# A change to a kernel

A Trainium2 kernel in Tile. Each change is traced through the code before it is run; then its result is given, and at the end why.

## The kernel

This version passes the check below. Lines that stand in the diff are not repeated here, as marked.

~~~python
import math
from contextlib import ExitStack
import concourse.bass as bass
import concourse.tile as tile
from concourse import mybir
from concourse.masks import make_identity
from concourse._compat import with_exitstack
F32 = mybir.dt.float32
AF = mybir.ActivationFunctionType
ALU = mybir.AluOpType
AX = mybir.AxisListType
P = 128
LN_EPS = 1e-05
DEN_EPS = 1e-06
GATE_MIN = 0.25
def bcast(ap, n):
    shape = list(ap.shape)
    return ap.unsqueeze(len(shape)).to_broadcast(shape + [n])
@with_exitstack
def kernel_body(
    ctx: ExitStack,
    tc: tile.TileContext,
    query: bass.AP,
    wqk: bass.AP,
    wv: bass.AP,
    wo: bass.AP,
    router_w: bass.AP,
    router_b: bass.AP,
    w1: bass.AP,
    w3: bass.AP,
    w2: bass.AP,
    c0: bass.AP,
    wmod0: bass.AP,
    wqkvw: bass.AP,
    wout: bass.AP,
    Wr: bass.AP,
    br: bass.AP,
    W1: bass.AP,
    W2: bass.AP,
    c1: bass.AP,
    wmod1: bass.AP,
    out: bass.AP,
):
    nc = tc.nc
    B, S, D = query.shape
    E0, _, F = w1.shape
    E1 = W1.shape[0]
    H = wqk.shape[1] // 2
    DH = wv.shape[1] // H
    KD = D // P
    NT = S // P
    NF = F // P
    HB = B // 2
    NG = 4
    GW = D // NG
    HD = 4
    NH1 = D // NG // HD
    RB = S // NH1
# ... lines 59 to 67 stand in the diff
        return psum.tile([P, D], F32, tag="o", name=name, bufs=2)
    def ps_m(shape, name):
        return psum.tile(shape, F32, tag="m", name=name, bufs=2)
    x = [xpool.tile([P, NT, D], F32, tag=f"x{b}", name=f"x{b}") for b in range(B)]
    nc.sync.dma_start(x[0], query[0].rearrange("(t p) d -> p t d", p=P))
    ident = const.tile([P, P], F32, name="ident")
    make_identity(nc, ident)
    ones = const.tile([P, P], F32, name="ones")
    nc.gpsimd.memset(ones, 1.0)
    tri = const.tile([P, P], F32, name="tri")
    nc.gpsimd.affine_select(
# ... lines 79 to 95 stand in the diff
    nc.sync.dma_start(Wr_sb, Wr.rearrange("(k p) e -> p k e", p=P))
    rb_sb = const.tile([P, E0], F32, name="rb_sb")
# ... lines 98 to 105 stand in the diff
            nc.sync.dma_start(cT, c.rearrange("(k p) b -> p k b", p=P))
            wm = mp.tile([P, KD, 6 * D], F32, tag="wm", name=f"wm{l}")
# ... lines 108 to 209 stand in the diff
        wv_sb = ap.tile([P, KD, H * DH], F32, tag="wv", name="wv_sb", bufs=1)
        nc.sync.dma_start(wv_sb, wv.rearrange("(k p) n -> p k n", p=P))
        NJ = H * DH // P
        wo_sb = ap.tile([P, NJ, D], F32, tag="wo", name="wo_sb", bufs=1)
        nc.sync.dma_start(wo_sb, wo.rearrange("(j p) d -> p j d", p=P))
        for b in range(1, B):
            nc.sync.dma_start(x[b], query[b].rearrange("(t p) d -> p t d", p=P))
# ... lines 217 to 224 stand in the diff
                    nc.tensor.matmul(
                        pq[:, t, :], hT[:, k, t * P : (t + 1) * P], wqk_sb[:, k, :],
                        start=(k == 0), stop=(k == KD - 1),
                    )
            th = ap.tile([P, NT, 2 * H], F32, tag="th", name=f"th{b}")
            nc.scalar.activation(th, pq, AF.Tanh)
            cs = ap.tile([P, NT, 2, 2 * H], F32, tag="cs", name=f"cs{b}")
            nc.scalar.activation(cs[:, :, 0, :], th, AF.Sin, bias=halfpi, scale=math.pi / 4)
            nc.scalar.activation(cs[:, :, 1, :], th, AF.Sin, scale=math.pi / 4)
            pd = ps_m([P, NT, 2, H], f"pd{b}")
            for t in range(NT):
                for u in range(t + 1):
                    nc.tensor.matmul(
                        pd[:, t], tri if u == t else ones, cs[:, u, :, H:],
                        start=(u == 0), stop=(u == t),
                    )
            ab = ap.tile([P, NT, 2, H], F32, tag="ab", name=f"ab{b}")
            rd = ap.tile([P, NT, H], F32, tag="rd", name=f"rd{b}")
            for i in range(2):
                nc.vector.tensor_mul(ab[:, :, i, :], cs[:, :, i, :H], pd[:, :, i, :])
            nc.vector.tensor_add(rd, ab[:, :, 0, :], ab[:, :, 1, :])
            nc.vector.tensor_scalar(rd, rd, DEN_EPS, None, ALU.add)
            nc.vector.reciprocal(rd, rd)
            for i in range(2):
                nc.vector.tensor_mul(ab[:, :, i, :], cs[:, :, i, :H], rd)
            carry = {}
            for t in range(NT):
                hdT = ap.tile([P, NJ, P], F32, tag="hdT", name=f"hdT{b}_{t}")
                for g in range(H // HG):
                    pv = ps_h(f"pv{b}_{t}_{g}")
                    for k in range(KD):
                        nc.tensor.matmul(
                            pv, hT[:, k, t * P : (t + 1) * P], wv_sb[:, k, g * 512 : (g + 1) * 512],
                            start=(k == 0), stop=(k == KD - 1),
                        )
                    kv = ap.tile([P, 2, HG, DH], F32, tag="kv", name=f"kv{b}_{t}_{g}", bufs=5)
                    for i in range(2):
                        nc.vector.tensor_mul(
                            kv[:, i],
                            pv.rearrange("p (h e) -> p h e", h=HG),
                            bcast(cs[:, t, i, H + g * HG : H + (g + 1) * HG], DH),
                        )
                    hd = []
                    for i in range(2):
                        pc = ps_h(f"pc{b}_{t}_{g}_{i}")
                        if t > 0:
                            nc.tensor.matmul(
                                pc, ones, carry[g][:, i].rearrange("p h e -> p (h e)"),
                                start=True, stop=False,
                            )
                        nc.tensor.matmul(
                            pc, tri, kv[:, i].rearrange("p h e -> p (h e)"),
                            start=(t == 0), stop=True,
                        )
                        hi = ap.tile([P, HG, DH], F32, tag=f"hd{i}", name=f"hd{b}_{t}_{g}_{i}")
                        nc.vector.tensor_mul(
                            hi,
                            pc.rearrange("p (h e) -> p h e", h=HG),
                            bcast(ab[:, t, i, g * HG : (g + 1) * HG], DH),
                        )
                        hd.append(hi)
                    if t == 0:
                        carry[g] = kv
                    elif t < NT - 1:
                        sums = ap.tile([P, 2, HG, DH], F32, tag="sums", name=f"sums{b}_{t}_{g}", bufs=4)
                        nc.gpsimd.tensor_tensor(sums, carry[g], kv, ALU.add)
                        carry[g] = sums
                    nc.vector.tensor_add(hd[0], hd[0], hd[1])
                    heads = hd[0].rearrange("p h e -> p (h e)")
                    pt = ps_m([P, 4, P], f"pht{b}_{t}_{g}")
                    for j in range(4):
                        nc.tensor.transpose(pt[:, j, :], heads[:, j * P : (j + 1) * P], ident)
                    nc.scalar.copy(hdT[:, 4 * g : 4 * g + 4, :], pt)
                po = ps_o(f"poa{b}_{t}")
                for j in range(NJ):
                    nc.tensor.matmul(
                        po, hdT[:, j, :], wo_sb[:, j, :], start=(j == 0), stop=(j == NJ - 1),
# ... lines 302 to 409 stand in the diff
        wq_sb.rearrange("p k i w c -> p k (i w c)"), wqkvw.rearrange("(k p) n -> p k n", p=P)
    )
    wout_sb = ap1.tile([P, KD, D], F32, tag="wout", name="wout_sb", bufs=1)
    nc.sync.dma_start(wout_sb, wout.rearrange("(k p) d -> p k d", p=P))
    GH = NH1 // 2
# ... lines 415 to 423 stand in the diff
            for gh in range(2):
                nm = f"{half}_{i}_{gh}"
                q = ap1.tile([P, NH1, NG * CW], F32, tag="q", name=f"q{nm}")
                for hb in range(NH1 // 4):
                    pq = ps_m([P, 4, NG, CW], f"pqk{nm}_{hb}")
                    for hh in range(4):
                        h = hb * 4 + hh
                        for k in range(KD):
                            nc.tensor.matmul(
                                pq[:, hh],
                                hT[:, k, h].rearrange("p b r -> p (b r)"),
                                wq_sb[:, k, i, :, gh * CW : (gh + 1) * CW],
                                start=(k == 0),
                                stop=(k == KD - 1),
                            )
                    nc.scalar.copy(
                        q[:, hb * 4 : hb * 4 + 4, :], pq.rearrange("p h w c -> p h (w c)")
                    )
                qv = q.rearrange("p h (w g d) -> p w d g h", w=NG, d=HD)
                full = [P, GC, NH1, NH1]
                for gc in range(GH // GC):
                    gs = slice(gc * GC, (gc + 1) * GC)
                    nm2 = f"{nm}_{gc}"
                    s = ap1.tile(full, F32, tag="s", name=f"s{nm2}")
                    for d in range(HD):
                        dst = s
                        if d:
                            dst = ap1.tile(full, F32, tag="pr", name=f"pr{nm2}_{d}")
                        nc.vector.tensor_tensor(
                            dst,
                            bcast(qv[:, 0, d, gs, :], NH1),
                            qv[:, 1, d, gs, :].unsqueeze(2).to_broadcast(full),
                            ALU.mult,
                        )
                        yield
                        if d:
                            nc.vector.tensor_add(s, s, dst)
                            yield
                    m = ap1.tile([P, GC, NH1], F32, tag="mx", name=f"mx{nm2}")
                    nc.vector.tensor_reduce(m, s, AX.X, ALU.max)
                    yield
                    nc.vector.tensor_tensor(s, s, bcast(m, NH1), ALU.subtract)
                    yield
                    nc.scalar.activation(s, s, AF.Exp, scale=HD ** -0.5)
                    nc.vector.tensor_reduce(m, s, AX.X, ALU.add)
                    nc.vector.reciprocal(m, m)
                    yield
                    g0 = gh * GH + gc * GC
                    oc = o[:, :, g0 * HD : (g0 + GC) * HD]
                    ov = oc.rearrange("p h (g d) -> p g d h", d=HD)
                    for d in range(HD):
                        pr = ap1.tile(full, F32, tag="pr", name=f"pv{nm2}_{d}")
                        nc.vector.tensor_tensor(
                            pr, s, qv[:, 2, d, gs, :].unsqueeze(2).to_broadcast(full), ALU.mult
                        )
                        yield
                        nc.vector.tensor_reduce(ov[:, :, d, :], pr, AX.X, ALU.add)
                        yield
                    o4 = oc.rearrange("p h (g d) -> p h g d", d=HD)
                    nc.vector.tensor_tensor(o4, o4, bcast(m.rearrange("p g h -> p h g"), HD), ALU.mult)
                    w0 = 3 * CW + gc * GC * HD
                    nc.vector.tensor_mul(oc, oc, q[:, :, w0 : w0 + GC * HD])
                    yield
            owT = ap1.tile([P, KD, HB, NH1, RQ], F32, tag="owT", name=f"owT{half}_{i}", bufs=4)
            for hb in range(NH1 // 4):
                pt = ps_m([GW, 4, P], f"pot{half}_{i}_{hb}")
                for hh in range(4):
                    nc.tensor.transpose(pt[:, hh, :], o[:, hb * 4 + hh, :], ident)
                pv = pt.rearrange("c h (b r u) -> c u b h r", b=HB, u=NG)
                for u in range(NG):
                    nc.scalar.copy(
                        owT[(u % 2) * GW : (u % 2 + 1) * GW, u // 2, :, hb * 4 : hb * 4 + 4, :],
                        pv[:, u],
                    )
                yield
            owTs.append(owT)
# ... lines 500 to 506 stand in the diff
                    nc.tensor.matmul(
                        po, owTs[i][:, k, t].rearrange("p h r -> p (h r)"), wout_sb[:, k, :],
# ... lines 509 to 533 stand in the diff
    import concourse.tile as _tile
    from concourse import mybir as _mybir
    from concourse.bass_utils import run_bass_kernel_spmd as _run
    a = {k: _np.asarray(v) for k, v in inputs.items()}
    H, D, DH = a["L0_attn_W_V"].shape
    ins = {
        "query": a["L0_attn_query"],
        "wqk": _np.concatenate([a["L0_attn_W_Q"][:, :, 0].T, a["L0_attn_W_K"][:, :, 0].T], axis=1),
        "wv": a["L0_attn_W_V"].transpose(1, 0, 2).reshape(D, H * DH),
        "wo": a["L0_attn_W_O"].transpose(2, 1, 0).reshape(H * DH, D),
        "router_w": a["L0_ffn_router_w"],
        "router_b": a["L0_ffn_router_b"],
        "w1": a["L0_ffn_w1"],
        "w3": a["L0_ffn_w3"],
        "w2": a["L0_ffn_w2"],
        "c0": a["L0_c"].T,
        "wmod0": a["L0_wmod"],
        "wqkvw": a["L1_attn_w_qkvw"],
        "wout": a["L1_attn_w_out"],
        "Wr": a["L1_ffn_Wr"],
        "br": a["L1_ffn_br"],
        "W1": a["L1_ffn_W1"],
        "W2": a["L1_ffn_W2"],
        "c1": a["L1_c"].T,
        "wmod1": a["L1_wmod"],
    }
    nc = _bacc.Bacc("TRN2", target_bir_lowering=False, num_devices=1)
    arrays, args = {}, []
    for name, v in ins.items():
        v = _np.ascontiguousarray(v)
        arrays[f"in_{name}_dram"] = v
        args.append(
            nc.dram_tensor(f"in_{name}_dram", v.shape, _mybir.dt.from_np(v.dtype), kind="ExternalInput").ap()
        )
    shape = a["L0_attn_query"].shape
    args.append(nc.dram_tensor("out_0_dram", shape, F32, kind="ExternalOutput").ap())
    with _tile.TileContext(nc) as tc:
        kernel_body(tc, *args)
    r = _run(nc, [arrays], core_ids=[0])
    return r.results[0]["out_0_dram"]
~~~

## The check

Each version is built for the chip and then run in the instruction-level simulator with its race detector on. The run must end, and the outputs must be finite and agree with the reference within bounds. A version can fail by a data race, a semaphore race, a deadlock, NaN or inf, wrong values, a read of memory that it has not written, or a refusal by the build. The simulator fills memory that was never written with NaN and refuses most reads of bytes that still belong to an earlier tile. Tile gives a tile its slot at its first write; tiles of one tag take their slots in the order in which the code first writes them, while other ready work may be reordered; a deadlock over slots is found when the kernel is built.

## Change 1, to the kernel above

~~~diff
--- before.py
+++ after.py
@@ -59,9 +59,10 @@
     RQ = RB // NG
     const = ctx.enter_context(tc.tile_pool(name="const", bufs=1))
     xpool = ctx.enter_context(tc.tile_pool(name="x", bufs=1))
-    wpool = ctx.enter_context(tc.tile_pool(name="w", bufs=4))
+    wpool = ctx.enter_context(tc.tile_pool(name="w", bufs=5))
     wk = ctx.enter_context(tc.tile_pool(name="wk", bufs=2))
     psum = ctx.enter_context(tc.tile_pool(name="psum", bufs=2, space=bass.MemoryType.PSUM))
+    dram = ctx.enter_context(tc.tile_pool(name="dram", bufs=1, space=bass.MemoryType.DRAM))
     def ps_h(name):
         return psum.tile([P, 512], F32, tag="h", name=name, bufs=4)
     def ps_o(name):
@@ -79,17 +80,25 @@
         out=tri, in_=ones, pattern=[[1, P]], compare_op=ALU.is_ge, fill=0.0,
         base=0, channel_multiplier=-1,
     )
-    sel = const.tile([B, B, P], F32, name="sel")
-    nc.gpsimd.memset(sel, 1.0)
-    nc.gpsimd.affine_select(
-        out=sel, in_=sel, pattern=[[-1, B], [0, P]], compare_op=ALU.is_equal, fill=0.0,
-        base=0, channel_multiplier=1,
-    )
     halfpi = const.tile([P, 1], F32, name="halfpi")
     nc.gpsimd.memset(halfpi, math.pi / 2)
     desc = const.tile([P, E1], F32, name="desc")
     for e in range(E1):
         nc.gpsimd.memset(desc[:, e : e + 1], float(E1 - e))
+    low = const.tile([P, E1, E1], F32, name="low")
+    nc.gpsimd.memset(low, 1.0)
+    nc.gpsimd.affine_select(
+        out=low, in_=low, pattern=[[1, E1], [-1, E1]], compare_op=ALU.is_ge, fill=0.0,
+        base=0, channel_multiplier=0,
+    )
+    TH = HB * NT
+    JMAX = 2 * TH + E0 - 1
+    iota_i = const.tile([P, JMAX], mybir.dt.int32, name="iota_i")
+    nc.gpsimd.iota(iota_i, pattern=[[1, JMAX]], base=0, channel_multiplier=0)
+    iota = const.tile([P, JMAX], F32, name="iota")
+    nc.vector.tensor_copy(iota, iota_i)
+    thr = const.tile([P, TH], F32, name="thr")
+    nc.vector.tensor_scalar(thr, iota[:, :TH], float(P), None, ALU.mult)
     rw_sb = const.tile([P, KD, E0], F32, name="rw_sb")
     nc.sync.dma_start(rw_sb, router_w.rearrange("(k p) e -> p k e", p=P))
     Wr_sb = const.tile([P, KD, E1], F32, name="Wr_sb")
@@ -98,8 +107,7 @@
     nc.sync.dma_start(rb_sb, router_b.partition_broadcast(P))
     br_sb = const.tile([P, E1], F32, name="br_sb")
     nc.sync.dma_start(br_sb, br.partition_broadcast(P))
-    modT = []
-    grow = const.tile([B, 4, D], F32, name="grow")
+    modT, mrows = [], []
     with tc.tile_pool(name="mod", bufs=2) as mp:
         for l, (c, wmod) in enumerate(((c0, wmod0), (c1, wmod1))):
             cT = mp.tile([P, KD, B], F32, tag="cT", name=f"cT{l}")
@@ -108,102 +116,88 @@
             nc.sync.dma_start(wm, wmod.rearrange("(k p) n -> p k n", p=P))
             sc = mp.tile([P, KD, B], F32, tag="sc", name=f"sc{l}")
             nc.scalar.activation(sc, cT, AF.Silu)
-            pm = ps_m([P, 4, KD, B], f"pmod{l}")
-            for j, col in enumerate((0, 1, 3, 4)):
-                for k in range(KD):
-                    for kk in range(KD):
-                        nc.tensor.matmul(
-                            pm[:, j, k, :],
-                            wm[:, kk, col * D + k * P : col * D + (k + 1) * P],
-                            sc[:, kk, :],
-                            start=(kk == 0),
-                            stop=(kk == KD - 1),
-                        )
-            mt = const.tile([P, 4, KD, B], F32, name=f"modT{l}")
-            nc.vector.tensor_copy(mt, pm)
-            for j in (1, 3):
-                nc.vector.tensor_scalar(mt[:, j], mt[:, j], 1.0, None, ALU.add)
-            modT.append(mt)
-            pg = ps_h(f"pgate{l}")
-            for g, col in enumerate((2, 5)):
+            rows = mp.tile([B, 6, D], F32, tag="rows", name=f"rows{l}")
+            flat = rows.rearrange("b c d -> b (c d)")
+            for n in range(3):
+                pr = ps_h(f"pmod{l}_{n}")
                 for kk in range(KD):
                     nc.tensor.matmul(
-                        pg[:B, g * D : (g + 1) * D],
-                        sc[:, kk, :],
-                        wm[:, kk, col * D : (col + 1) * D],
-                        start=(kk == 0),
-                        stop=(kk == KD - 1),
-                    )
-            sgn = mp.tile([B, 2 * D], F32, tag="sgn", name=f"sgn{l}")
-            nc.vector.tensor_scalar(sgn, pg[:B, :], 0.0, 2.0, ALU.is_ge, ALU.mult)
-            mag = mp.tile([B, 2 * D], F32, tag="mag", name=f"mag{l}")
-            nc.scalar.activation(mag, pg[:B, :], AF.Abs)
-            nc.vector.tensor_scalar(mag, mag, GATE_MIN, None, ALU.max)
-            nc.vector.scalar_tensor_tensor(
-                grow[:, 2 * l : 2 * l + 2, :].rearrange("b g d -> b (g d)"),
-                sgn, -1.0, mag, ALU.add, ALU.mult,
-            )
-    def gate_rows(j, b):
-        pg = ps_m([P, D], f"pgr{j}_{b}")
-        nc.tensor.matmul(pg, sel[:, b, :], grow[:, j, :], start=True, stop=True)
-        g = wk.tile([P, D], F32, tag="gate", name=f"gate{j}_{b}", bufs=5)
-        nc.scalar.copy(g, pg)
+                        pr[:B, :], sc[:, kk, :], wm[:, kk, n * 512 : (n + 1) * 512],
+                        start=(kk == 0), stop=(kk == KD - 1),
+                    )
+                nc.vector.tensor_copy(flat[:, n * 512 : (n + 1) * 512], pr[:B, :])
+            for j in (1, 4):
+                nc.vector.tensor_scalar(rows[:, j], rows[:, j], 1.0, None, ALU.add)
+            for j in (2, 5):
+                sgn = mp.tile([B, D], F32, tag="sgn", name=f"sgn{l}_{j}")
+                nc.vector.tensor_scalar(sgn, rows[:, j], 0.0, 2.0, ALU.is_ge, ALU.mult)
+                mag = mp.tile([B, D], F32, tag="mag", name=f"mag{l}_{j}")
+                nc.scalar.activation(mag, rows[:, j], AF.Abs)
+                nc.vector.tensor_scalar(mag, mag, GATE_MIN, None, ALU.max)
+                nc.vector.scalar_tensor_tensor(rows[:, j], sgn, -1.0, mag, ALU.add, ALU.mult)
+            md = dram.tile([B, 6, D], F32, name=f"md{l}")
+            nc.sync.dma_start(md, rows)
+            mrows.append(md)
+            pm = ps_m([P, 2, KD, B], f"pmT{l}")
+            for j in range(2):
+                for k in range(KD):
+                    nc.tensor.transpose(pm[:, j, k, :], rows[:, j, k * P : (k + 1) * P], ident[:B, :B])
+            mt = const.tile([P, 2, KD, B], F32, name=f"modT{l}")
+            nc.vector.tensor_copy(mt, pm)
+            modT.append(mt)
+    def mod_rows(l, j, n, b, name):
+        g = wk.tile([P, n, D], F32, tag=f"rows{n}", name=f"{name}{l}_{b}", bufs=3 if n == 1 else 2)
+        nc.sync.dma_start(g, mrows[l][b, j : j + n, :].partition_broadcast(P))
         return g
-    def norm_T(l, j, b, dst):
-        st = wk.tile([P, NT, 6], F32, tag="st", name=f"st{l}_{j}_{b}")
-        mv = wk.tile([P, NT, 2], F32, tag="mv", name=f"mv{l}_{j}_{b}")
+    def stats(b, nm):
+        st = wk.tile([P, NT, 6], F32, tag="st", name=f"st{nm}")
+        mv = wk.tile([P, NT, 2], F32, tag="mv", name=f"mv{nm}")
         for t in range(NT):
             nc.vector.bn_stats(st[:, t, :], x[b][:, t, :])
             nc.vector.bn_aggr(mv[:, t, :], st[:, t, :])
-        v = wk.tile([P, NT], F32, tag="var", name=f"var{l}_{j}_{b}")
+        v = wk.tile([P, NT], F32, tag="var", name=f"var{nm}")
         nc.vector.tensor_scalar(v, mv[:, :, 1], LN_EPS, None, ALU.add)
-        r = wk.tile([P, NT], F32, tag="rstd", name=f"rstd{l}_{j}_{b}")
+        r = wk.tile([P, NT], F32, tag="rstd", name=f"rstd{nm}")
         nc.scalar.activation(r, v, AF.Sqrt)
         nc.vector.reciprocal(r, r)
-        n = wk.tile([P, NT], F32, tag="newton", name=f"newton{l}_{j}_{b}")
+        n = wk.tile([P, NT], F32, tag="newton", name=f"newton{nm}")
         nc.vector.scalar_tensor_tensor(n, r, -0.5, r, ALU.mult, ALU.mult)
         nc.vector.tensor_mul(n, n, v)
         nc.vector.scalar_tensor_tensor(r, n, 1.5, r, ALU.add, ALU.mult)
-        xn = wk.tile([P, NT, D], F32, tag="xn", name=f"xn{l}_{j}_{b}", bufs=1)
+        return mv, r
+    def norm_T(l, b, dst):
+        mv, r = stats(b, f"{l}_{b}")
+        xn = wk.tile([P, NT, D], F32, tag="xn", name=f"xn{l}_{b}", bufs=1)
         for t in range(NT):
             nc.vector.tensor_scalar(
                 xn[:, t, :], x[b][:, t, :], mv[:, t, 0:1], r[:, t : t + 1],
                 ALU.subtract, ALU.mult,
             )
         for k in range(KD):
-            pt = ps_m([P, NT, P], f"pt{l}_{j}_{b}_{k}")
+            pt = ps_m([P, NT, P], f"pt{l}_{b}_{k}")
             for t in range(NT):
                 nc.tensor.transpose(pt[:, t, :], xn[:, t, k * P : (k + 1) * P], ident)
             flat = pt.rearrange("p t q -> p (t q)")
             if len(dst.shape) == 4:
                 flat = flat.rearrange("p (h r) -> p h r", h=dst.shape[2])
             nc.scalar.activation(
-                dst[:, k],
-                flat,
-                AF.Identity,
-                bias=modT[l][:, 2 * j, k, b : b + 1],
-                scale=modT[l][:, 2 * j + 1, k, b : b + 1],
+                dst[:, k], flat, AF.Identity,
+                bias=modT[l][:, 0, k, b : b + 1], scale=modT[l][:, 1, k, b : b + 1],
             )
-    def residual(po, gate, b, t, name, scale=None):
-        tmp = wk.tile([P, D], F32, tag="tmp", name=name, bufs=4)
-        if scale is None:
-            nc.vector.tensor_mul(tmp, po, gate)
-        else:
-            nc.vector.scalar_tensor_tensor(tmp, po, scale, gate, ALU.mult, ALU.mult)
+    def residual(po, gate, b, t, name):
+        tmp = wk.tile([P, D], F32, tag="tmp", name=name, bufs=2)
+        nc.vector.tensor_mul(tmp, po, gate)
         nc.gpsimd.tensor_tensor(x[b][:, t, :], x[b][:, t, :], tmp, ALU.add)
-    def load_expert(l, e):
-        parts = ((w1, "k"), (w3, "k"), (w2, "f")) if l == 0 else ((W1, "k"), (W2, "f"))
-        tiles = []
-        for n, (src, kind) in enumerate(parts):
-            wt = wpool.tile([P, KD * F], F32, tag="w", name=f"w{l}_{e}_{n}")
-            if kind == "k":
-                view = wt.rearrange("p (k f) -> p k f", k=KD)
-                nc.sync.dma_start(view, src[e].rearrange("(k p) f -> p k f", p=P))
-            else:
-                view = wt.rearrange("p (f d) -> p f d", f=NF)
-                nc.sync.dma_start(view, src[e].rearrange("(f p) d -> p f d", p=P))
-            tiles.append(view)
-        return tiles
+    zero = const.tile([P, D], F32, name="zero")
+    nc.gpsimd.memset(zero, 0.0)
+    slots = []
+    for i in range(2):
+        hs = dram.tile([JMAX * P, D], F32, name=f"hs{i}")
+        ys = dram.tile([JMAX * P, D], F32, name=f"ys{i}")
+        init = nc.sync.dma_start(
+            hs.rearrange("(j p) d -> p j d", p=P), zero.unsqueeze(1).to_broadcast([P, JMAX, D])
+        ).ins
+        slots.append({"hs": hs, "ys": ys, "before": [init]})
     with tc.tile_pool(name="at0", bufs=2) as ap:
         wqk_sb = ap.tile([P, KD, 2 * H], F32, tag="wqk", name="wqk_sb", bufs=1)
         nc.sync.dma_start(wqk_sb, wqk.rearrange("(k p) n -> p k n", p=P))
@@ -217,8 +211,8 @@
         HG = 512 // DH
         for b in range(B):
             hT = ap.tile([P, KD, S], F32, tag="hT0", name=f"hT0_{b}")
-            norm_T(0, 0, b, hT)
-            ga = gate_rows(0, b)
+            norm_T(0, b, hT)
+            ga = mod_rows(0, 2, 1, b, "ga")[:, 0]
             pq = ps_m([P, NT, 2 * H], f"pq{b}")
             for t in range(NT):
                 for k in range(KD):
@@ -302,108 +296,234 @@
                     )
                 residual(po, ga, b, t, f"ra{b}_{t}")
     fp = ctx.enter_context(tc.tile_pool(name="ffn", bufs=2))
-    def first_max(v, E, name):
-        m = wk.tile([P, NT], F32, tag="rm", name=f"m{name}", bufs=4)
+    SYNC = mybir.DependencyInfo(mybir.DependencyClass.Sync, mybir.DependencyReason.DATA)
+    SPE = mybir.EngineType.SP
+    PAD = TH // 2
+    def first_max(v, E, m, o, name):
         nc.vector.tensor_reduce(m, v, AX.X, ALU.max)
-        o = wk.tile([P, NT, E], F32, tag="ro", name=f"o{name}", bufs=4)
         nc.vector.tensor_tensor(o, v, bcast(m, E), ALU.is_equal)
         nc.vector.tensor_mul(o, o, desc[:, :E].unsqueeze(1).to_broadcast([P, NT, E]))
         k = wk.tile([P, NT], F32, tag="rm", name=f"k{name}", bufs=4)
         nc.vector.tensor_reduce(k, o, AX.X, ALU.max)
         nc.vector.tensor_tensor(o, o, bcast(k, E), ALU.is_equal)
-        return o, m
-    def route(l, i, b, hT):
-        E = E0 if l == 0 else E1
-        r_sb, b_sb = (rw_sb, rb_sb) if l == 0 else (Wr_sb, br_sb)
-        pl = ps_m([P, NT, E], f"pl{l}_{b}")
-        for t in range(NT):
-            for k in range(KD):
-                nc.tensor.matmul(
-                    pl[:, t, :], hT[:, k, i, t * P : (t + 1) * P], r_sb[:, k, :],
-                    start=(k == 0), stop=(k == KD - 1),
-                )
-        z = wk.tile([P, NT, E], F32, tag="z", name=f"z{l}_{b}")
-        nc.vector.tensor_tensor(z, pl, b_sb.unsqueeze(1).to_broadcast([P, NT, E]), ALU.add)
-        gt = fp.tile([P, NT, E], F32, tag="gt", name=f"gt{l}_{b}", bufs=5)
-        if l == 0:
-            s = wk.tile([P, NT], F32, tag="rs", name=f"s{b}")
-            nc.vector.tensor_reduce(s, z, AX.X, ALU.max)
-            nc.vector.tensor_tensor(z, z, bcast(s, E), ALU.subtract)
-            nc.scalar.activation(z, z, AF.Exp)
-            nc.vector.tensor_reduce(s, z, AX.X, ALU.add)
-            nc.vector.reciprocal(s, s)
-            nc.vector.tensor_mul(z, z, bcast(s, E))
-            o1, _ = first_max(z, E, f"a{b}")
-            z2 = wk.tile([P, NT, E], F32, tag="z2", name=f"z2_{b}")
-            nc.vector.scalar_tensor_tensor(z2, o1, -2.0, z, ALU.mult, ALU.add)
-            o2, _ = first_max(z2, E, f"b{b}")
-            nc.vector.tensor_add(o1, o1, o2)
-            nc.vector.tensor_mul(z, z, o1)
-            nc.vector.tensor_reduce(s, z, AX.X, ALU.add)
-            nc.vector.reciprocal(s, s)
-            nc.vector.tensor_mul(gt, z, bcast(s, E))
-        else:
-            nc.scalar.activation(z, z, AF.Exp, scale=-1.0)
-            nc.vector.tensor_scalar(z, z, 1.0, None, ALU.add)
-            nc.vector.reciprocal(z, z)
-            o, m = first_max(z, E, f"c{b}")
-            nc.vector.tensor_mul(gt, o, bcast(m, E))
-        return gt
-    loaded = {}
-    def ffn(l, batches, order, nxt, pump):
-        hT = fp.tile([P, KD, HB, S], F32, tag="hT", name=f"hTf{l}_{batches[0]}")
-        gates, gts = [], []
-        for i, b in enumerate(batches):
-            norm_T(l, 1, b, hT[:, :, i, :])
-            gates.append(gate_rows(2 * l + 1, b))
-            gts.append(route(l, i, b, hT))
-        for n, e in enumerate(order):
-            if (l, e) not in loaded:
-                loaded[l, e] = load_expert(l, e)
-            ws = loaded.pop((l, e))
-            for i, b in enumerate(batches):
-                if i == 1:
-                    after = (l, order[n + 1]) if n + 1 < len(order) else nxt
-                    if after == (l, e):
-                        loaded[after] = ws
-                    elif after is not None:
-                        loaded[after] = load_expert(*after)
-                gT = []
-                for f in range(NF):
-                    fs = slice(f * P, (f + 1) * P)
-                    p1 = ps_h(f"p1_{l}_{e}_{b}_{f}")
+    class Moe:
+        def __init__(self, l, batches, slots):
+            self.l, self.batches = l, batches
+            self.nm = nm = f"{l}_{batches[0]}"
+            self.E = E0 if l == 0 else E1
+            self.C = 2 if l == 0 else 1
+            self.J = self.C * TH + self.E - 1
+            self.slots = slots
+            self.hs, self.ys = slots["hs"], slots["ys"]
+        def route(self):
+            l, E, C, nm = self.l, self.E, self.C, self.nm
+            r_sb, b_sb = (rw_sb, rb_sb) if l == 0 else (Wr_sb, br_sb)
+            ht = fp.tile([P, TH, D], F32, tag="ht", name=f"ht{nm}", bufs=1)
+            acc = [
+                fp.tile([P, PAD + TH, E], F32, tag=f"acc{i}", name=f"acc{i}_{nm}", bufs=1)
+                for i in range(3)
+            ]
+            for a in acc:
+                nc.gpsimd.memset(a[:, :PAD, :], 0.0)
+            ch = [fp.tile([P, TH, E], F32, tag=f"ch{i}", name=f"ch{i}_{nm}", bufs=1) for i in range(C)]
+            self.gp = [fp.tile([P, TH], F32, tag=f"gp{i}", name=f"gp{i}_{nm}", bufs=2) for i in range(C)]
+            for i, b in enumerate(self.batches):
+                bm = f"{l}_{b}"
+                ts_ = slice(i * NT, (i + 1) * NT)
+                ss = mod_rows(l, 3, 2, b, "ss")
+                mv, r = stats(b, f"f{bm}")
+                for t in range(NT):
+                    h = ht[:, i * NT + t, :]
+                    nc.vector.scalar_tensor_tensor(
+                        h, x[b][:, t, :], mv[:, t, 0:1], ss[:, 1], ALU.subtract, ALU.mult
+                    )
+                    nc.vector.scalar_tensor_tensor(h, h, r[:, t : t + 1], ss[:, 0], ALU.mult, ALU.add)
+                yield
+                hT = fp.tile([P, KD, S], F32, tag="hTr", name=f"hTr{bm}", bufs=1)
+                for k in range(KD):
+                    pt = ps_m([P, NT, P], f"ptr{bm}_{k}")
+                    for t in range(NT):
+                        nc.tensor.transpose(pt[:, t, :], ht[:, i * NT + t, k * P : (k + 1) * P], ident)
+                    nc.scalar.copy(hT[:, k], pt.rearrange("p t q -> p (t q)"))
+                pl = ps_m([P, NT, E], f"pl{bm}")
+                for t in range(NT):
                     for k in range(KD):
                         nc.tensor.matmul(
-                            p1, ws[0][:, k, fs], hT[:, k, i, :], start=(k == 0), stop=(k == KD - 1)
-                        )
-                    g = fp.tile([P, S], F32, tag="gT", name=f"gT{l}_{e}_{b}_{f}", bufs=12)
-                    if l == 0:
-                        p3 = ps_h(f"p3_{l}_{e}_{b}_{f}")
+                            pl[:, t, :], hT[:, k, t * P : (t + 1) * P], r_sb[:, k, :],
+                            start=(k == 0), stop=(k == KD - 1),
+                        )
+                yield
+                z = wk.tile([P, NT, E], F32, tag="z", name=f"z{bm}")
+                nc.vector.tensor_tensor(z, pl, b_sb.unsqueeze(1).to_broadcast([P, NT, E]), ALU.add)
+                now = acc[0][:, PAD + i * NT : PAD + (i + 1) * NT, :]
+                m = [g[:, ts_] for g in self.gp]
+                o = [c_[:, ts_, :] for c_ in ch]
+                if l == 0:
+                    s = wk.tile([P, NT], F32, tag="rs", name=f"s{b}")
+                    nc.vector.tensor_reduce(s, z, AX.X, ALU.max)
+                    nc.vector.tensor_tensor(z, z, bcast(s, E), ALU.subtract)
+                    nc.scalar.activation(z, z, AF.Exp)
+                    nc.vector.tensor_reduce(s, z, AX.X, ALU.add)
+                    nc.vector.reciprocal(s, s)
+                    nc.vector.tensor_mul(z, z, bcast(s, E))
+                    first_max(z, E, m[0], o[0], f"a{b}")
+                    nc.vector.scalar_tensor_tensor(z, o[0], -2.0, z, ALU.mult, ALU.add)
+                    first_max(z, E, m[1], o[1], f"b{b}")
+                    nc.vector.tensor_add(now, o[0], o[1])
+                    nc.vector.tensor_add(s, m[0], m[1])
+                    nc.vector.reciprocal(s, s)
+                    for q in m:
+                        nc.vector.tensor_mul(q, q, s)
+                else:
+                    nc.scalar.activation(z, z, AF.Exp, scale=-1.0)
+                    nc.vector.tensor_scalar(z, z, 1.0, None, ALU.add)
+                    nc.vector.reciprocal(z, z)
+                    first_max(z, E, m[0], o[0], f"c{b}")
+                    nc.vector.tensor_copy(now, o[0])
+                yield
+            src, dst, other = acc
+            for n in range(TH.bit_length() - 1):
+                sh = 1 << n
+                nc.vector.tensor_add(
+                    dst[:, PAD:, :], src[:, PAD:, :], src[:, PAD - sh : PAD - sh + TH, :]
+                )
+                src, dst, other = (dst, other, src) if n == 0 else (dst, src, other)
+            pre = src[:, PAD - 1 : PAD - 1 + TH, :]
+            pk = ps_m([P, TH, E], f"pk{nm}")
+            nc.tensor.matmul(pk, tri, acc[0][:, PAD:, :], start=True, stop=False)
+            nc.tensor.matmul(pk, ones, pre, start=False, stop=True)
+            pn = ps_m([P, E], f"pn{nm}")
+            nc.tensor.matmul(pn, ones, src[:, PAD + TH - 1, :], start=True, stop=True)
+            cmp_ = wk.tile([P, E, TH], F32, tag="cmp", name=f"cmp{nm}", bufs=1)
+            nc.vector.tensor_tensor(
+                cmp_, bcast(pn, TH), thr.unsqueeze(1).to_broadcast([P, E, TH]), ALU.is_gt
+            )
+            nt = wk.tile([P, E], F32, tag="nt", name=f"nt{nm}")
+            nc.vector.tensor_reduce(nt, cmp_, AX.X, ALU.add)
+            upto = wk.tile([P, E, E], F32, tag="upto", name=f"upto{nm}", bufs=1)
+            nc.vector.tensor_tensor(
+                upto, low[:, :E, :E], nt.unsqueeze(1).to_broadcast([P, E, E]), ALU.mult
+            )
+            end = wk.tile([P, E], F32, tag="end", name=f"end{nm}")
+            nc.vector.tensor_reduce(end, upto, AX.X, ALU.add)
+            base = wk.tile([P, E], F32, tag="base", name=f"base{nm}")
+            nc.vector.tensor_sub(base, end, nt)
+            nc.vector.tensor_scalar(base, base, float(P), -1.0, ALU.mult, ALU.add)
+            rank = fp.tile([P, TH, E], F32, tag="rank", name=f"rank{nm}", bufs=1)
+            nc.vector.tensor_tensor(rank, pk, base.unsqueeze(1).to_broadcast([P, TH, E]), ALU.add)
+            self.pos = []
+            for i in range(C):
+                nc.vector.tensor_mul(ch[i], ch[i], rank)
+                p_ = fp.tile([P, TH], mybir.dt.int32, tag=f"pos{i}", name=f"pos{i}_{nm}", bufs=2)
+                with nc.allow_low_precision("whole numbers"):
+                    nc.vector.tensor_reduce(p_, ch[i], AX.X, ALU.add)
+                self.pos.append(p_)
+            J = self.J
+            past = wk.tile([1, J, E], F32, tag="past", name=f"past{nm}", bufs=1)
+            nc.vector.tensor_tensor(
+                past, bcast(iota[0:1, :J], E), end[0:1].unsqueeze(1).to_broadcast([1, J, E]), ALU.is_ge
+            )
+            which = wk.tile([1, J], F32, tag="which", name=f"which{nm}", bufs=1)
+            nc.vector.tensor_reduce(which, past, AX.X, ALU.add)
+            self.which = fp.tile([1, J], mybir.dt.int32, tag="whichi", name=f"whichi{nm}", bufs=2)
+            nc.vector.tensor_scalar(self.which, which, float(E - 1), None, ALU.min)
+            yield
+            self.scattered, self.loads = [], []
+            for t in range(TH):
+                for i in range(C):
+                    ins = nc.gpsimd.indirect_dma_start(
+                        out=self.hs,
+                        out_offset=bass.IndirectOffsetOnAxis(ap=self.pos[i][:, t : t + 1], axis=0),
+                        in_=ht[:, t, :],
+                        in_offset=None,
+                    ).ins
+                    for s in self.slots["before"]:
+                        tc.add_manual_dep(ins, s.name, SYNC, reason="slots are free")
+                    tc.declare_no_dep(ins, group=f"sc{nm}", reason="each row has its own slot")
+                    tc.add_to_no_dep_group(f"sc{nm}", ins)
+                    self.scattered.append(ins)
+                if t % 4 == 3:
+                    yield
+        def tile(self, j):
+            l, nm = self.l, f"{self.nm}_{j}"
+            e = nc.values_load(
+                self.which[0:1, j : j + 1], engines=[SPE], min_val=0, max_val=self.E - 1,
+                skip_runtime_bounds_check_because="a count of at most E, cut to E - 1",
+            )
+            ws = []
+            for n, (src, kind) in enumerate(
+                ((w1, "k"), (w3, "k"), (w2, "f")) if l == 0 else ((W1, "k"), (W2, "f"))
+            ):
+                wt = wpool.tile([P, KD * F], F32, tag="w", name=f"w{nm}_{n}")
+                m = KD if kind == "k" else NF
+                view = wt.rearrange("p (m f) -> p m f", m=m)
+                nc.sync.dma_start(
+                    view, src[bass.ds(e, 1)].rearrange("o (m p) f -> p (o m) f", p=P)
+                )
+                ws.append(view)
+            xs = fp.tile([P, D], F32, tag="xs", name=f"xs{nm}", bufs=3)
+            ld = nc.sync.dma_start(xs, self.hs[j * P : (j + 1) * P, :]).ins
+            self.loads.append(ld)
+            for s in self.scattered:
+                tc.add_manual_dep(ld, s.name, SYNC, reason="rows of the slots")
+            pt = ps_m([P, KD, P], f"pxs{nm}")
+            for k in range(KD):
+                nc.tensor.transpose(pt[:, k, :], xs[:, k * P : (k + 1) * P], ident)
+            xT = fp.tile([P, KD, P], F32, tag="xT", name=f"xT{nm}", bufs=3)
+            nc.scalar.copy(xT, pt)
+            g = fp.tile([P, NF, P], F32, tag="g", name=f"g{nm}", bufs=2)
+            for q in range(NF // 4):
+                gq = g[:, 4 * q : 4 * q + 4, :].rearrange("p f t -> p (f t)")
+                pp = []
+                for n in range(len(ws) - 1):
+                    p1 = ps_h(f"p{n}_{nm}_{q}")
+                    for f4 in range(4):
+                        f = 4 * q + f4
                         for k in range(KD):
                             nc.tensor.matmul(
-                                p3, ws[1][:, k, fs], hT[:, k, i, :], start=(k == 0), stop=(k == KD - 1)
+                                p1[:, f4 * P : (f4 + 1) * P], ws[n][:, k, f * P : (f + 1) * P], xT[:, k, :],
+                                start=(k == 0), stop=(k == KD - 1),
                             )
-                        nc.scalar.activation(g, p1, AF.Silu)
-                        nc.vector.tensor_mul(g, g, p3)
-                    else:
-                        nc.scalar.activation(g, p1, AF.Gelu)
-                    gT.append(g)
-                    pump()
+                    pp.append(p1)
+                nc.scalar.activation(gq, pp[0], AF.Silu if l == 0 else AF.Gelu)
+                if l == 0:
+                    nc.vector.tensor_mul(gq, gq, pp[1])
+            po = ps_o(f"po{nm}")
+            for f in range(NF):
+                nc.tensor.matmul(po, g[:, f, :], ws[-1][:, f, :], start=(f == 0), stop=(f == NF - 1))
+            y = fp.tile([P, D], F32, tag="y", name=f"y{nm}", bufs=3)
+            nc.scalar.copy(y, po)
+            nc.sync.dma_start(self.ys[j * P : (j + 1) * P, :], y)
+        def combine(self):
+            l = self.l
+            for i, b in enumerate(self.batches):
+                gb = mod_rows(l, 5, 1, b, "gb")[:, 0]
                 for t in range(NT):
-                    po = ps_o(f"po{l}_{e}_{b}_{t}")
-                    for f in range(NF):
-                        nc.tensor.matmul(
-                            po, gT[f][:, t * P : (t + 1) * P], ws[-1][:, f, :],
-                            start=(f == 0), stop=(f == NF - 1),
-                        )
-                    residual(po, gates[i], b, t, f"rf{l}_{e}_{b}_{t}", gts[i][:, t, e : e + 1])
-                if l == 1 and n == len(order) - 1:
+                    tt = i * NT + t
+                    for c in range(self.C):
+                        yg = fp.tile([P, D], F32, tag="yg", name=f"yg{l}_{b}_{t}_{c}", bufs=4)
+                        nc.gpsimd.indirect_dma_start(
+                            out=yg,
+                            out_offset=None,
+                            in_=self.ys,
+                            in_offset=bass.IndirectOffsetOnAxis(ap=self.pos[c][:, tt : tt + 1], axis=0),
+                        )
+                        nc.vector.scalar_tensor_tensor(
+                            yg, yg, self.gp[c][:, tt : tt + 1], gb, ALU.mult, ALU.mult
+                        )
+                        nc.gpsimd.tensor_tensor(x[b][:, t, :], x[b][:, t, :], yg, ALU.add)
+                if l == 1:
                     nc.sync.dma_start(out[b].rearrange("(t p) d -> p t d", p=P), x[b])
+        def run(self, steps, n):
+            for j in range(self.J):
+                self.tile(j)
+                for _ in range(n):
+                    next(steps, None)
+            for _ in steps:
+                pass
+            self.slots["before"] = self.loads
     first, second = list(range(HB)), list(range(HB, B))
     even, odd = list(range(0, B, 2)), list(range(1, B, 2))
-    fwd0, fwd1 = list(range(E0)), list(range(E1))
-    loaded[0, 0] = load_expert(0, 0)
-    ffn(0, first, fwd0, (0, E0 - 1), lambda: None)
     ap1 = ctx.enter_context(tc.tile_pool(name="at1", bufs=2))
     wq_sb = ap1.tile([P, KD, NG, NG, GW], F32, tag="wq", name="wq_sb", bufs=1)
     nc.sync.dma_start(
@@ -415,9 +535,9 @@
     GC = 2
     CW = GH * HD
     def attend(half, owTs):
-        hT = fp.tile([P, KD, NH1, HB, RB], F32, tag="hT", name=f"hTa{half}")
+        hT = ap1.tile([P, KD, NH1, HB, RB], F32, tag="hTa", name=f"hTa{half}", bufs=1)
         for i in range(HB):
-            norm_T(1, 0, half * HB + i, hT[:, :, :, i, :])
+            norm_T(1, half * HB + i, hT[:, :, :, i, :])
             yield
         for i in range(NG):
             o = ap1.tile([P, NH1, GW], F32, tag="o", name=f"o{half}_{i}", bufs=1)
@@ -500,7 +620,7 @@
     def attend_out(half, owTs):
         for i in range(NG):
             b = 2 * i + half
-            ga = gate_rows(2, b)
+            ga = mod_rows(1, 2, 1, b, "ga")[:, 0]
             for t in range(HB):
                 po = ps_o(f"pao{b}_{t}")
                 for k in range(KD):
@@ -509,25 +629,28 @@
                         start=(k == 0), stop=(k == KD - 1),
                     )
                 residual(po, ga, b, t, f"rao{b}_{t}")
-    def pumped(steps, n):
-        def pump():
-            for _ in range(n):
-                next(steps, None)
-        return pump
+    m0, m1 = Moe(0, first, slots[0]), Moe(0, second, slots[1])
+    for _ in m0.route():
+        pass
+    m0.run(m1.route(), 1)
+    m0.combine()
     owA, owB = [], []
-    steps = attend(0, owA)
-    ffn(0, second, fwd0[::-1], (1, 0), pumped(steps, 7))
-    for _ in steps:
-        pass
+    m1.run(attend(0, owA), 20)
+    m1.combine()
+    m2, m3 = Moe(1, even, slots[0]), Moe(1, odd, slots[1])
     steps = attend(1, owB)
     for _ in range(HB):
         next(steps)
     attend_out(0, owA)
-    ffn(1, even, fwd1, (1, E1 - 1), pumped(steps, 4))
-    for _ in steps:
+    for _ in m2.route():
         pass
+    m2.run(steps, 30)
+    m2.combine()
     attend_out(1, owB)
-    ffn(1, odd, fwd1[::-1], None, lambda: None)
+    for _ in m3.route():
+        pass
+    m3.run(iter(()), 0)
+    m3.combine()
 def kernel(**inputs):
     import numpy as _np
     import concourse.bacc as _bacc
~~~

### Trace

1. Hunks in order.
   - Pools: `w` 4→5 slots; new DRAM pool.
   - Constants: `sel` removed; `low`, `iota_i`, `iota`, `thr` added.
   - Modulation: rows built on B partitions in three 512-column pieces (tag `h`), sent to DRAM `md{l}`; `modT` keeps only shift/scale 0 and 1.
   - `mod_rows`, `stats`, a shorter `norm_T`, `residual` with `tmp` bufs 2, `zero`, and two `hs`/`ys` DRAM slot pairs.
   - Attention 0: gate by `mod_rows`.
   - Class `Moe`: routing, prefix counts, scatter, per-tile expert, gather. Tags `ht`, `acc*`, `ch*`, `gp*`, `hTr`, `rank`, `pos*`, `whichi`, `xs`, `xT`, `g`, `y`, `yg`.
   - `attend`: hT moves to `ap1`, bufs 1.
   - The main sequence is rewritten.

2. Sizes. `b = 2 * i + half` with NG=4 gives B=8, HB=4. HB·RB=128 lanes gives RB=32, S=512, NT=4. The old `pg` of 2·D in 512 columns gives D=256, KD=2; 6·D=1536=3·512, so the three pieces cover `flat`. TH=16, PAD=8. E0, E1 and F are not printed; E0=4, E1=8, F=1024 are assumed for trial numbers, hence JMAX=35.

3. Modulation. Rows 0..5 are shift, scale, gate, shift, scale, gate; `for j in (1, 4)` adds 1 to the scales, `(2, 5)` clamps the gates. Transposing `rows[:, j, ks]` [8,128] with `ident[:B,:B]` gives [128,8]. `norm_T` uses modT 0 and 1. `ss[:, 1]` is row 4 and `ss[:, 0]` row 3. Gates read rows 2 and 5. The DRAM write is followed by reads of the same `md` tile, tracked by tile. All readers of `grow`, `sel` and `gate_rows` are gone, including the one in `attend_out`.

4. Would `md`, `hs`, `ys` with bufs=1 collide across loop trips if the tag came from the variable? The passing kernel holds `mt = const.tile(..., name=f"modT{l}")` twice live at bufs=1, and both trips are read later, so in that SBUF pool distinct names without a `tag=` give distinct slots.

5. PSUM. h 4 + o 2 + m 2 = 8 banks, unchanged. `pl` is written before a yield and read after it; with n=1 only `pxs` of one tile comes between, so slots a and b suffice. `pk` and `pn` take both m slots and are read by `cmp_` and `rank` with no other m tile in between. `attend` holds no m tile over a yield.

6. Prefix scan. `TH.bit_length() - 1` = 4 steps, shifts 1, 2, 4, 8. n=0: acc1 = acc0 + shift; then src=acc1, dst=acc2. n=1: acc2; n=2: acc1; n=3: acc2. acc0 is never overwritten. The largest shift reads from PAD-8=0, and `memset(a[:, :PAD, :])` covers all three pads. `pre` starts at PAD-1, an exclusive prefix. The last entry is the total.

7. Position. `tri` keeps j≥p, so its matmul gives an inclusive rank within the tile of tokens; `ones`@pre adds earlier tiles. `base = (end-nt)·128 - 1` makes it zero-based. `nt` counts thresholds 0,128,..,1920 below n; n≤2048 gives at most 16. `low` keeps i-k≥0, so `end` is a running sum. Tiles used ≤ 2·16+E-1 = J, as each expert wastes less than one tile. Two choices of a token are different experts because `-2.0` pushes the first winner below zero. Every row index is therefore unique. Numbers are small integers, exact in fp32; the int32 reduce stands under `allow_low_precision`.

8. `which`: count of e with j≥end[e], cut to E-1. j=0 gives the first expert that has tokens; a tail tile gives E-1, legal. The DMA slices `src[bass.ds(e, 1)]` in range. For layer 1, J=16+E1-1 must be ≤ JMAX=31+E0, i.e. E1≤E0+16; 23 against 35 on the trial numbers.

9. Gating. First maximum into `gp` slices, ties cut by `desc`, positive and falling over the first E entries. Layer 0 divides both by m0+m1, equal to the old masked sum. Layer 1 keeps the sigmoid. h=(x-mean)·scale·r+shift equals the old affine order but for rounding.

10. Do scatter and load of `hs` race? Scatters wait for `init` through `before`; each `ld` gets a Sync dep on every member of `self.scattered`. For `m2`, `before` is `m0.loads`; `run` sets it after its loop, and `m2.route()` reads it later, at its scatters. `m3` does the same with `m1.loads`. The Trainium skill's DMA page says that DMAs through one engine are not ordered and completion must be waited for; the Sync edges supply that. Scatters inside a group are unordered but have disjoint rows by step 7.

11. Unwritten DRAM? `init` zeroes all JMAX·128 rows of `hs`, so padding rows are finite. Every one of J tiles writes `ys`, and gathers hit rows below J·128. m2/m3 reuse `ys` filled earlier; their writes after m0's/m1's gathers are accesses to the same tile in printed order, which tile orders.

12. Expert tile. p1 blocks f4 are four sequential groups in disjoint columns of one bank, each closed before the next starts. `start` clears bits but not data, so finished columns stay. g [f, tok] against `ws[-1][:, f, :]` gives [tok, D].

13. Weight slots. Layer 0: tile 0 takes 0,1,2; tile 1 takes 3,4 and then slot 0, freed when tile 0's `n=0` matmuls end. Those need `xs` of tile 0, whose load waits for the scatters and for none of tile 1's weights. No cycle.

14. Reuse of bufs=1 and 2 tags. `ht` of m1 waits for m0's scatters, all traced before `m0.run`. `gp`, `pos`, `whichi` hold m0 and m1; m2 is the third and comes after `m0.combine`; m3 after `m1.combine`. `hTa` bufs=1: attend(0) is drained by `m1.run`. The fifth `owT` in attend(1) comes after `attend_out(0)`.

15. Order on x. attend(0) norms x[0..3] after `m0.combine`. attend(1) takes four steps, all norms, after `m1.combine` and before `attend_out(0)`. m2 handles even batches, updated by half 0; m3 handles odd after `attend_out(1)`. Both write `out`.

16. SBUF peak, trial sizes, in bytes.
   - const: 3,596. x: 32,768. w: 5·8192=40,960.
   - wk: xn 4096, rows1 3072, rows2 4096, tmp 2048, rest about 2,750; 16,064.
   - ffn: ht 16384, acc 2304, ch 768, hTr 4096, rank 512, gp/pos/whichi 832, xs+xT+y 9216, g 8192, yg 4096; 46,400.
   - at1: 8192+2048+16384+4096+16384+4096+4096+256+16384=71,936.
   - Total 211,724 against about 208 KiB. About 1.2 KiB is left, so padding matters, and F is not printed; F=512 would free over 20 KiB.

17. Operand rules. `pn` or `pk` is the single PSUM input of its VectorE op; GpSimd ops touch SBUF only; indirect DMAs issue from GpSimd; no DMA casts. `values_load` on SP reads an int32 [1,1] written by VectorE. The Trainium skill does not say how its registers are allotted; no printed line shows a conflict.

18. Weighing. No wrong index, missing order or unwritten read was found. The riskiest new access is the scatter/load through `hs`, closed by `tc.add_manual_dep(ld, s.name, SYNC, ...)`. What remains open is the tight space sum and the builder's view of dynamic slices. The forecast is a pass.

Verdict before the run: it passes the check (chance of passing: 77 in 100).

### Result

The version passed the check. It also gave the right result on a Trainium2 chip.

## Why change 1 passed

A near version produced NaN or inf:

~~~text
NonfiniteError: hs0_0_2737 has 24832 nan elements, 75.78125%
~~~

From that version to this one (the hunks that bear on the fault; 7 others are left out):

~~~diff
--- before.py
+++ after.py
@@ -189,4 +189,14 @@
         nc.vector.tensor_mul(tmp, po, gate)
         nc.gpsimd.tensor_tensor(x[b][:, t, :], x[b][:, t, :], tmp, ALU.add)
+    zero = const.tile([P, D], F32, name="zero")
+    nc.gpsimd.memset(zero, 0.0)
+    slots = []
+    for i in range(2):
+        hs = dram.tile([JMAX * P, D], F32, name=f"hs{i}")
+        ys = dram.tile([JMAX * P, D], F32, name=f"ys{i}")
+        init = nc.sync.dma_start(
+            hs.rearrange("(j p) d -> p j d", p=P), zero.unsqueeze(1).to_broadcast([P, JMAX, D])
+        ).ins
+        slots.append({"hs": hs, "ys": ys, "before": [init]})
     with tc.tile_pool(name="at0", bufs=2) as ap:
         wqk_sb = ap.tile([P, KD, 2 * H], F32, tag="wqk", name="wqk_sb", bufs=1)
@@ -304,6 +314,6 @@
             self.C = 2 if l == 0 else 1
             self.J = self.C * TH + self.E - 1
-            self.hs = dram.tile([self.J * P, D], F32, name=f"hs{nm}")
-            self.ys = dram.tile([self.J * P, D], F32, name=f"ys{nm}")
+            self.slots = slots
+            self.hs, self.ys = slots["hs"], slots["ys"]
         def route(self):
             l, E, C, nm = self.l, self.E, self.C, self.nm
@@ -428,4 +438,6 @@
                         in_offset=None,
                     ).ins
+                    for s in self.slots["before"]:
+                        tc.add_manual_dep(ins, s.name, SYNC, reason="slots are free")
                     tc.declare_no_dep(ins, group=f"sc{nm}", reason="each row has its own slot")
                     tc.add_to_no_dep_group(f"sc{nm}", ins)
~~~

The place most easily broken is the padding rows of `hs`. The scatters write one row for each choice of each token (two per token in layer 0), but `self.J = self.C * TH + self.E - 1` reserves whole 128-row tiles per expert, and `tile(j)` loads all 128 rows into `xs`. The rows no token reached must still hold something. The line that fills them is `init = nc.sync.dma_start(hs.rearrange("(j p) d -> p j d", p=P), zero.unsqueeze(1)...)`. It covers all `JMAX` blocks, and the scatters are held behind it through `self.slots["before"]`, which starts as `[init]`.

The near version took `self.hs = dram.tile(...)` fresh in each `Moe` and never filled it. Its message names `hs0_0`, the buffer of `m0`. 24832 NaN elements are 75.78125% of 32768, which is 128 rows of 256. So 97 rows of that tile were unwritten and 31 had been scattered. The reading access is likely the `xs` load; the message does not name it.

The deciding rule comes from the check's text: memory never written is NaN. Each padding row stays in its own output row and no `pos` points at it, so its values are never gathered. Zeros there therefore do not change the output. What stale DRAM would do on a chip in the near version was not run.

The trace in hindsight. The forecast was right. Step 11 decided it: `init` zeroes all `JMAX * P` rows, the very fill whose absence gave the NaN. Step 10 gives the order of fill, scatter and load. The recount agrees: the scan ends in acc2, the tile bound in layer 0 is 32 + E - 1, and the SBUF total is 211,724 bytes, leaving about 1,200. The message's 32768 elements fit 128 rows with D=256. Steps 2, 8 and 16 used guessed E0, E1 and F. Step 17 left the registers behind `values_load` open. The pass settles that the build accepts the space, the dynamic weight slices and those register loads at the real shapes. The chip run gave the right result as well, although one run does not prove the absence of a race.

To carry over. When dense expert work becomes a scatter into padded per-expert tiles that are loaded whole, count the rows no token reaches. Check that a write covers them and is ordered before the scatters.
